# A change to a kernel

A Trainium2 kernel in raw Bass. Each change is traced through the code before it is run; then its result is given, and at the end why.

## The inputs

The reference program's inputs, by name, type and shape:

~~~text
L0_attn_x: float32 [8, 1024, 256]
L0_attn_w_qkva: float32 [768, 256]
L0_attn_gamma: float32 [256]
L0_ffn_router_w: float32 [256, 8]
L0_ffn_w0_kernel: float32 [8, 256, 1368]
L0_ffn_w1_kernel: float32 [8, 256, 1368]
L0_ffn_wo_kernel: float32 [8, 1368, 256]
~~~

## The kernel

This version passes the check below. Parts that the changes do not touch are left out, as marked.

~~~python
from contextlib import ExitStack
import numpy as np
import concourse.bass as bass
from concourse import mybir
F32 = mybir.dt.float32
F32R = mybir.dt.float32r
BF16 = mybir.dt.bfloat16
I32 = mybir.dt.int32
ALU = mybir.AluOpType
ACT = mybir.ActivationFunctionType
AXX = mybir.AxisListType.X
P = 128
PREPARE = (5, 7)
LN_EPS = 1e-5
NORM_MIN = 1e-12
SCATTER_SPLIT = 2
FREE_MUL = 2
FREE_DOWN = 3
FREE_ROWS = 2
class Turn:
    def __init__(self, value):
        self.value = value
    def plus(self, n):
        return Turn(self.value + n)
    @property
    def parity(self):
        return self.value % 2
def wait(eng, sem, turn, per, more):
    if turn.value * per + more > 0:
        eng.wait_ge(sem, turn.value * per + more)
class Chain:
    def __init__(self, eng, sem, per):
        self.eng, self.sem, self.per = eng, sem, per
    def begin(self, turn, done=0):
        self.turn, self.n = turn, done
    def link(self, instruction):
        self.n += 1
        instruction.then_inc(self.sem, 1)
        wait(self.eng, self.sem, self.turn, self.per, self.n)
    def end(self):
        assert self.n == self.per, (self.n, self.per)
def lines(ap):
    return ap.rearrange("p (i q c) -> p q i c", q=4, c=4)
def build(nc, x_in, w_qkva, gamma_in, router_in, w0_in, w1_in, wo_in, out):
    G, S, D = x_in.shape
    E, _, H = w0_in.shape
    CAP = (2 * S // E + 3) // 4 * 4
    KD = D // P
    TILES = S // P
    HT = TILES // 2
    T = HT * P
    NCH = 3 * D // P
    HC = -(-H // P)
    HLAST = H - (HC - 1) * P
    REC = 8
    GT1, GT2, EX1, TOK, SRC = range(5)
    ESLOTS = G * CAP
    NSLOT = E * ESLOTS
    FT = ESLOTS // T
    FJ = T // P
    NTOK = G * S
    UCOL = 2 * KD * P
    WCOL = UCOL + D
    STAGES = 4
    XSLOTS = 3
    XG = TILES * D
    LEAD = 96
    AHEAD = 12
    assert (G, KD, TILES, FT, T, FJ) == (8, 2, 8, 4, 512, 4) and E * 16 <= P
    slots = nc.dram_tensor("slots", [NSLOT + 4 * S, REC], F32, kind="Internal").ap()
    x2_rows = [nc.dram_tensor(f"x2_rows{t}", [2 * S + 1, D], F32, kind="Internal").ap() for t in range(FT)]
    out_rows = out.rearrange("g s c -> (g s) c")
    with ExitStack() as ctx:
        def sb(name, shape, dt=F32):
            return ctx.enter_context(nc.sbuf_tensor(name, shape, dt))
        def sem(name):
            return ctx.enter_context(nc.semaphore(name))
# ... lines 78 to 82 left out
        def ahead(name):
            sb(name + "_lead", [P, P - AHEAD - 4])
            tile = sb(name, [P, 2 * KD * T + 8], F32R)[:, 4:4 + 2 * KD * T]
            sb(name + "_tail", [P, AHEAD - 4])
            return tile.rearrange("p (b k t) -> p b k t", b=2, k=KD)
# ... lines 88 to 100 left out
        hlo = sb("hlo", [P, 3, T], F32R)
        ident = sb("ident", [P, P])
        before = sb("before", [P, P], BF16)
        ones = sb("ones", [P, P], BF16)
# ... lines 105 to 135 left out
        sloti = sb("sloti", [P, 2, 2, TILES], I32)
        part = sb("part", [P, FJ, D])
        gsel = sb("gsel", [P, 2, FJ])
        gslot = sb("gslot", [P, 2, FJ])
# ... lines 140 to 147 left out
        bank = [ctx.enter_context(nc.psum_tensor(f"bank{i}", [P, 512], F32)) for i in range(8)]
        tA = bank[0:2]
        pa, pkv, pq = bank[2], bank[3], bank[4]
        tC = bank[5:7]
        lg = bank[7][:, 0:TILES * E]
        cum = bank[7][:, 128:128 + 2 * (TILES + 1) * E].rearrange("p (k t e) -> p k t e", k=2, e=E)
        tot = cum[:, 0, TILES, :]
        tr = bank[0]
        yb = [bank[4], bank[1], bank[5], bank[7]]
        def in_drain(e, t):
            return e == 0 and t < 2
        KEPT = range(5, HC)
        SPARE = {5: 0, 6: 1, 7: 2}
        assert (HC, KEPT[-1], UCOL) == (11, 10, T)
        def final(e, t):
            return e == E - 1 and t == FT - 1
        def h_high(e, t, hc):
            if final(e, t) and hc in SPARE:
                return whi[:, SPARE[hc], :]
            return hhi[:, hc % 3, :]
        def h_low(e, t, hc):
            if final(e, t) and hc in SPARE:
                return wlo[:, SPARE[hc], :]
            return hlo[:, hc % 3, :]
        def up_gate(e, t, hc):
            return bank[2] if (HC * t + hc) % 2 == 0 or in_drain(e, t) else bank[6]
        def up_value(e, t, hc):
            return bank[3]
        def y_half(e, t, j):
            if in_drain(e, t):
                return yb[j // 2][:, (j % 2) * D:(j % 2 + 1) * D]
            return yb[j][:, 0:D]
        def bank_user(e, t, hc):
            c = HC * t + hc
            return c - 1 if in_drain(e, t) or (e, t, hc) == (0, 2, 0) else c - 2
# ... lines 183 to 190 left out
        wq_t = sem("wq_t")
        wq_hi = sem("wq_hi")
        wq_lo = sem("wq_lo")
        consts_raw = sem("consts_raw")
        stats_chain1 = sem("stats_chain1")
# ... lines 196 to 203 left out
        t1 = sem("t1")
        split_hi = sem("split_hi")
        split_lo = sem("split_lo")
        a_done = sem("a_done")
        kv_done = sem("kv_done")
        q_done = sem("q_done")
        sig_done = sem("sig_done")
# ... lines 211 to 253 left out
        def xslot(g, h, j, n=1):
            at = (g.value % XSLOTS) * XG + (h * HT + j) * D
            return xring[:, bass.ds(at, n * D)]
        def pipeline(stage_fn):
            for i in range(-2, G):
                stage_fn(Turn(i))
        before_last, last_group = Turn(G - 2), Turn(G - 1)
        SCATTERED = 16 * 2 * HT
        def wait_scattered(eng, g, h):
            if g.value >= 2:
                eng.wait_ge(scattered[h][g.parity], SCATTERED * (g.value // 2))
        def live(i, ahead):
            return 0 <= i.value + ahead < G
        def experts(eng, fn):
            for e in range(E):
                fn(e, e == E - 1)
        def weight_loads(sync, e, hc):
            n = P if hc < HC - 1 else HLAST
            c = slice(hc * P, hc * P + n)
            s = hc % STAGES
            for k, w in enumerate((w0_in, w1_in)):
                src = w[bass.ds(e, 1), :, c].rearrange("o (k p) h -> p (o k) h", p=P)
                dst = stage[:, s, k * KD * P:(k + 1) * KD * P].rearrange("p (k h) -> p k h", k=KD)[:, :, 0:n]
                sync.dma_start(dst, src).then_inc(w_staged[s], 16)
            sync.dma_start(stage[0:n, s, 2 * KD * P:WCOL],
                           wo_in[bass.ds(e, 1), c, :].rearrange("o h m -> h (o m)")).then_inc(w_staged[s], 16)
# ... lines 280 to 282 left out
        def staged(eng, e, hc):
            s = hc % STAGES
            eng.wait_ge(w_staged[s], 48 * per_stage[s] * e + 48 * (hc // STAGES + 1))
        def chunk_before(hc):
            return hc - STAGES if hc >= STAGES else max(c for c in range(HC) if c % STAGES == hc) - HC
        @block.sync
        def _(sync):
            def ring_half(g, h):
                at = (g.value % XSLOTS) * XG + h * HT * D
                return xring[:, bass.ds(at, HT * D)].rearrange("p (j c) -> p j c", j=HT)
            def load_x(g, h):
                if g.value >= XSLOTS:
                    wait(sync, x1_stored[h], g, 16, -16 * (XSLOTS - 1))
                    wait(sync, norm2, g, 2, -2 * XSLOTS + h + 1)
                wait(sync, x_loaded[h], g, 16, 0)
                sync.dma_start(
                    ring_half(g, h),
                    x_in[bass.ds(g.value, 1), h * T:(h + 1) * T, :].rearrange("o (j p) c -> p (o j) c", p=P),
                ).then_inc(x_loaded[h], 16)
            def store_x1(g, h):
                wait(sync, x1_done, g, 2, h + 1)
                wait(sync, x1_stored[h], g, 16, 0)
                sync.dma_start(
                    out[bass.ds(g.value, 1), h * T:(h + 1) * T, :].rearrange("o (j p) c -> p (o j) c", p=P),
                    ring_half(g, h),
                ).then_inc(x1_stored[h], 16)
            def first_weights(a, b):
                for hc in range(a, b):
                    sync.wait_ge(w_split0, chunk_before(hc) + 1)
                    weight_loads(sync, 0, hc)
            def store_x2(g, h):
                wait(sync, norm2, g, 2, h + 1)
                wait(sync, x2_stored[h], g, 16, 0)
                at = g.parity * S + h * T
                sync.dma_start(x2_rows[g.value // 2][at:at + T, :].rearrange("(j p) c -> p j c", p=P),
                               rows[:, g.parity, h * HT:(h + 1) * HT, :]).then_inc(x2_stored[h], 16)
            def empty_slots():
                tile_slots = slots[0:NSLOT, :].rearrange("(e t p j) c -> t p e (j c)", e=E, t=FT, j=FJ)
                for t in range(FT):
                    src = fill[:, t // 2, :, :].rearrange("p j c -> p (j c)")
                    sync.dma_start(tile_slots[t], src.unsqueeze(1).to_broadcast([P, E, FJ * REC])).then_inc(emptied, 16)
                    sync.dma_start(x2_rows[t][2 * S:2 * S + 1, :].rearrange("o (p c) -> p (o c)", p=P),
                                   zero[:, :]).then_inc(emptied, 16)
# ... lines 326 to 339 left out
            def step(i):
                for h in range(2):
                    store_x1(i.plus(-1), h)
                    store_x2(i.plus(-1), h)
                    if i.value + 2 < G:
                        load_x(i.plus(2), h)
            def load_records(e, t):
                if e == 0:
                    for h in range(2):
                        for p in range(2):
                            sync.wait_ge(scattered[h][p], SCATTERED * (t + 1))
                else:
                    sync.wait_ge(rows_free, FT * (e - 1) + t + 1 + FREE_ROWS)
                src = slots[0:NSLOT, :].rearrange("(e s) c -> e s c", e=E)[bass.ds(e, 1), t * T:(t + 1) * T, :]
                sync.dma_start(slot_records[:, t], src.rearrange("o (p j) c -> p (o j) c", p=P)).then_inc(
                    records_loaded[t], 16)
# ... lines 356 to 372 left out
            def expert(e, last):
                for t in range(FT):
                    if e > 0 and t == 0:
                        load_records(e, FT - 1)
                    elif t > 0 and not last:
                        load_records(e + 1, t - 1)
                    if t == FT - 1 and not last:
                        for hc in range(HC):
                            sync.wait_ge(w_split, HC * e + HC + chunk_before(hc) + 1)
                            weight_loads(sync, e + 1, hc)
            experts(sync, expert)
        @block.gpsimd
        def _(pool):
            pool.sem_inc(rows_free, FREE_ROWS)
            pool.memset(ident[:, :], 0.0).then_inc(consts_raw, 1)
            pool.memset(before[:, :], 1.0).then_inc(consts_raw, 1)
            pool.wait_ge(consts_raw, 2)
            pool.affine_select(out=ident[:, :], in_=ident[:, :], compare_op=ALU.not_equal, fill=1.0, base=0,
                               pattern=[[-1, P]], channel_multiplier=1)
            pool.affine_select(out=before[:, :], in_=before[:, :], compare_op=ALU.is_gt, fill=0.0, base=0,
# ... lines 393 to 412 left out
            def powers1(g):
                if g.value == 0:
                    for h in range(2):
                        pool.wait_ge(stats1, h + 1)
                        pool.tensor_tensor(sc1[:, 0, h, :], ve1[:, h, :], halves[:, h, :], ALU.pow).then_inc(pow1, 1)
                    return
                wait(pool, stats1, g, 1, 2)
                flat = [a.rearrange("p h j -> p (h j)") for a in (sc1[:, g.parity], ve1[:, :, :], halves[:, :, :])]
                pool.tensor_tensor(flat[0], flat[1], flat[2], ALU.pow).then_inc(pow1, 1)
            def powers2(g, h):
                wait(pool, stats2, g, 2, h + 1)
                pool.tensor_tensor(sc2[:, h, :], ve2[:, h, :], halves[:, 0, :], ALU.pow).then_inc(pow2, 1)
            def scatter(g, a, b):
                if a == 0:
                    pool.wait_ge(emptied, 16 * 2 * FT)
                    wait(pool, routed, g, 1, 1)
                for t in range(a, b):
                    for k in range(2):
                        pool.indirect_dma_start(
                            slots[:, :], bass.IndirectOffsetOnAxis(sloti[:, g.parity, k, t:t + 1], 0),
                            records[:, g.parity, t, :], None).then_inc(scattered[t // HT][g.parity], 16)
            def gather(e, t):
                n, p = FT * e + t, t % 2
                pool.wait_ge(records_loaded[t], 16 * (e + 1))
                if e == 0:
                    for h in range(2):
                        pool.wait_ge(x2_stored[h], 16 * 2 * (t + 1))
                if n >= 2:
                    pool.wait_ge(ft, KD * (n - 1))
                for j in range(FJ):
                    idx = slot_records[:, t, j, SRC:SRC + 1].bitcast(I32)
                    pool.indirect_dma_start(rows2[:, p, j, :], None, x2_rows[t][:, :],
                                            bass.IndirectOffsetOnAxis(idx, 0)).then_inc(rows_loaded[p], 16)
# ... lines 446 to 491 left out
        def _(act):
            act.sem_inc(y_read, FJ)
            act.wait_ge(consts_made, 1)
            act.activation(nb2[:, 0, 0:1], halves[:, 0, 0:1], ACT.Sigmoid)
            def sigmoid(g, h, ch):
                wait(act, a_done, g, 4, 2 * h + ch + 1)
                act.activation(sig[:, ch, :], pa[:, :], ACT.Sigmoid).then_inc(sig_done, 1)
            def normalise1(g, h):
                if g.value == 0:
                    act.wait_ge(fac1, h + 1)
                else:
                    wait(act, fac1, g, 1, 2)
                wait(act, t1, g, 2, h)
                for j in range(HT):
                    last = act.activation(xn[:, j, :], xslot(g, h, j), ACT.Identity,
                                          bias=nb1[:, g.parity, h, j:j + 1], scale=sc1[:, g.parity, h, j:j + 1])
                last.then_inc(norm1, 1)
            def split1(g, h):
                if g.value == 0:
                    act.wait_ge(consts_loaded, 32)
                wait(act, t1, g, 2, h + 1)
                for k in range(KD):
                    act.activation(xThi[:, h, k, :], tA[k][:, :], ACT.Copy, scale=gamma[:, k:k + 1]).then_inc(split_hi, 1)
            def normalise2(g, h):
                wait(act, fac2, g, 2, h + 1)
                wait(act, x2_stored[h], g, 16, -16)
                wait(act, t2, g, 2, h - 3)
                for j in range(HT):
                    last = act.activation(rows[:, g.parity, h * HT + j, :], xslot(g, h, j), ACT.Identity,
                                          bias=nb2[:, h, j:j + 1], scale=sc2[:, h, j:j + 1])
                last.then_inc(norm2, 1)
            def read_t2(g, h):
                wait(act, t2, g, 2, h + 1)
                wait(act, logits, g, 2, h)
                for k in range(KD):
                    act.activation(x2nT[:, k, :], tC[k][:, :], ACT.Copy).then_inc(x2nT_done, 1)
            def exponent(g):
                wait(act, shifted, g, 1, 1)
                act.activation(ex[:, :, :], dl[:, :, :], ACT.Exp).then_inc(exps, 1)
            def projection_weights():
                act.wait_ge(wq_t, 1)
                for k in range(KD):
                    for a, b in ((0, 512), (512, NCH * P)):
                        act.activation(wThi[:, k, a:b], bank[2 + 2 * k + a // 512][:, 0:b - a],
                                       ACT.Copy).then_inc(wq_hi, 1)
            def first_weights(hc):
                staged(act, 0, hc)
                act.activation(whi[:, hc, :], stage[:, hc % STAGES, 0:UCOL], ACT.Copy)
                act.activation(wo[:, hc, 0, :], stage[:, hc % STAGES, UCOL:WCOL], ACT.Copy).then_inc(w_hi0, 1)
            def prepare(e, t, k):
                act.wait_ge(ft, KD * FT * e + KD * t + k + 1)
                act.activation(xThi[:, t % 2, k, :], tr[:, :], ACT.Copy).then_inc(fx_hi, 1)
# ... lines 544 to 599 left out
            def next_weights(e, hc):
                staged(act, e + 1, hc)
                act.wait_ge(down, HC * FT * e + HC * (FT - 1) + hc + 1 + FREE_DOWN)
                act.activation(whi[:, hc, :], stage[:, hc % STAGES, 0:UCOL], ACT.Copy)
                act.activation(wo[:, hc, 0, :], stage[:, hc % STAGES, UCOL:WCOL], ACT.Copy).then_inc(w_hi, 1)
            def expert(e, last):
                for t in range(FT):
# ... lines 607 to 635 left out
                    for j in range(FJ):
# ... lines 637 to 648 left out
                        else:
                            act.activation(part[:, j, :], yb[j][:, D:2 * D], ACT.Copy,
                                           scale=gslot[:, t % 2, j:j + 1]).then_inc(part_done, 1)
            experts(act, expert)
        @block.vector
        def _(dve):
# ... lines 655 to 659 left out
            MIN_VAR = LN_EPS * NORM_MIN ** 2 / D
            def statistics1(g, h, a=0, b=HT):
                wait(dve, x_loaded[h], g, 16, 16)
                for j in range(a, b):
                    last = dve.bn_stats(st1[:, h, j, :], xslot(g, h, j))
                if b == HT:
                    last.then_inc(stats_chain1, 1)
            def spread1(g, h):
                wait(dve, stats_chain1, g, 4, 2 * h + 1)
                for j in range(HT):
                    last = dve.bn_aggr(mv1[:, h, j, :], st1[:, h, j, :])
                last.then_inc(stats_chain1, 1)
            def variance1(g):
                wait(dve, stats_chain1, g, 4, 4)
                dve.tensor_scalar(ve1[:, :, :], mv1[:, :, :, 1], MIN_VAR, None, ALU.max).then_inc(stats1, 1)
            def factors1(g):
                wait(dve, pow1, g, 1, 2)
                dve.scalar_tensor_tensor(out=nb1[:, g.parity], in0=mv1[:, :, :, 0], scalar=-1.0, in1=sc1[:, g.parity],
                                         op0=ALU.mult, op1=ALU.mult).then_inc(fac1, 1)
            def variance_first(h):
                dve.wait_ge(stats_chain1, 2 * h + 2)
                dve.tensor_scalar(ve1[:, h, :], mv1[:, h, :, 1], MIN_VAR, None, ALU.max).then_inc(stats1, 1)
            def factors_first(h):
                dve.wait_ge(pow1, h + 1)
                dve.scalar_tensor_tensor(out=nb1[:, 0, h, :], in0=mv1[:, h, :, 0], scalar=-1.0, in1=sc1[:, 0, h, :],
                                         op0=ALU.mult, op1=ALU.mult).then_inc(fac1, 1)
            def split1(g, h, k):
                wait(dve, split_hi, g, 4, 2 * h + k + 1)
                dve.scalar_tensor_tensor(out=xTlo[:, h, k, :], in0=tA[k][:, :], scalar=gamma[:, k:k + 1],
                                         in1=xThi[:, h, k, :].bitcast(F32), op0=ALU.mult,
                                         op1=ALU.subtract).then_inc(split_lo, 1)
            def scan(g, h, ch):
                n = 2 * h + ch + 1
                wait(dve, sig_done, g, 4, n)
                wait(dve, kv_done, g, 4, n)
                dve.tensor_tensor_scan(y[:, h, ch, :], sig[:, ch, :], pkv[:, :],
                                       0.0 if h == 0 else y[:, 0, ch, T - 1:T], ALU.mult, ALU.add).then_inc(scan_done, 1)
            def outputs(g, h, ch):
                n = 2 * h + ch + 1
                wait(dve, scan_done, g, 4, n)
                wait(dve, q_done, g, 4, n)
                wait(dve, back, g, 2, h - 1)
                dve.tensor_tensor(z[:, h, ch, :], pq[:, :], y[:, h, ch, :], ALU.mult).then_inc(z_done, 1)
            def residual(g, h, m):
                wait(dve, back, g, 2, h + 1)
                at = xslot(g, h, 2 * m, 2)
                ins = dve.tensor_tensor(at, at, tC[m][:, :], ALU.add)
                if m == 1:
                    ins.then_inc(x1_done, 1)
            def statistics2(g, h, j):
                if j == 0:
                    wait(dve, x1_done, g, 2, h + 1)
                ins = dve.bn_stats(st2[:, h, j, :], xslot(g, h, j))
                if j == HT - 1:
                    ins.then_inc(stats_chain2, 1)
            def spread2(g, h):
                wait(dve, stats_chain2, g, 4, 2 * h + 1)
                for j in range(HT):
                    last = dve.bn_aggr(mv2[:, h, j, :], st2[:, h, j, :])
                last.then_inc(stats_chain2, 1)
            def variance2(g, h):
                wait(dve, stats_chain2, g, 4, 2 * h + 2)
                dve.tensor_scalar(ve2[:, h, :], mv2[:, h, :, 1], LN_EPS, None, ALU.add).then_inc(stats2, 1)
            def factors2(g, h):
                wait(dve, pow2, g, 2, h + 1)
                dve.scalar_tensor_tensor(out=nb2[:, h, :], in0=mv2[:, h, :, 0], scalar=-1.0, in1=sc2[:, h, :],
                                         op0=ALU.mult, op1=ALU.mult).then_inc(fac2, 1)
            def over_experts(ap):
                return ap.unsqueeze(2).to_broadcast([P, TILES, E])
            def flat(ap):
                return ap.rearrange("p t e -> p (t e)")
# ... lines 731 to 733 left out
            def choose(g, a, b):
                for n in range(a, b):
                    choice(g, n)
# ... lines 737 to 773 left out
            def place(g, a, b):
                for n in range(a, b):
                    placing(g, n)
# ... lines 777 to 824 left out
            def projection_weights():
                for k in range(KD):
                    for m, (a, b) in enumerate(((0, 512), (512, NCH * P))):
                        dve.wait_ge(wq_hi, 2 * k + m + 1)
                        dve.tensor_tensor(wTlo[:, k, a:b], bank[2 + 2 * k + m][:, 0:b - a],
                                          wThi[:, k, a:b].bitcast(F32), ALU.subtract).then_inc(wq_lo, 1)
            def gates(e, t):
                dve.wait_ge(records_loaded[t], 16 * (e + 1))
                record = slot_records[:, t]
                dve.scalar_tensor_tensor(out=gsel[:, 0, :], in0=record[:, :, EX1], scalar=expert_no[:, :],
                                         in1=record[:, :, GT1], op0=ALU.is_equal, op1=ALU.mult)
                in_gate.begin(Turn(e), t)
                in_gate.link(dve.scalar_tensor_tensor(out=gsel[:, 1, :], in0=record[:, :, EX1],
                                                      scalar=expert_no[:, :], in1=record[:, :, GT2],
                                                      op0=ALU.not_equal, op1=ALU.mult))
                dve.tensor_tensor(gslot[:, t % 2, :], gsel[:, 0, :], gsel[:, 1, :], ALU.add).then_inc(gate_done, 1)
            def prepare(e, t, k):
                p = t % 2
                dve.wait_ge(fx_hi, KD * FT * e + KD * t + k + 1)
                dve.tensor_tensor(xTlo[:, p, k, :], tr[:, :], xThi[:, p, k, :].bitcast(F32),
                                  ALU.subtract).then_inc(fx_lo, 1)
            def first_weights(hc):
                dve.wait_ge(w_hi0, hc + 1)
                dve.tensor_tensor(wlo[:, hc, :], stage[:, hc % STAGES, 0:UCOL], whi[:, hc, :].bitcast(F32),
                                   ALU.subtract)
                dve.tensor_tensor(wo[:, hc, 1, :], stage[:, hc % STAGES, UCOL:WCOL], wo[:, hc, 0, :].bitcast(F32),
                                   ALU.subtract).then_inc(w_split0, 1)
# ... lines 852 to 866 left out
            def step(i):
                S, A, B, C, Dg = (live(i, n) for n in (2, 1, 0, -1, -2))
                first, ahead, back1, back2 = i.plus(2), i.plus(1), i.plus(-1), i.plus(-2)
                if C:
                    residual(back1, 0, 0)
                    residual(back1, 0, 1)
                if A:
                    statistics1(ahead, 1)
                    spread1(ahead, 1)
                    variance1(ahead)
                if C:
                    for j in range(HT):
                        statistics2(back1, 0, j)
                    spread2(back1, 0)
                    variance2(back1, 0)
                if Dg:
                    choose(back2, 0, 2)
                scan(i, 0, 0)
                if i.value == G - 1:
                    outputs(i, 0, 0)
                if C:
                    factors2(back1, 0)
                if A:
                    factors1(ahead)
                if i.value < G - 1:
                    outputs(i, 0, 0)
                if Dg:
                    choose(back2, 2, 3)
                split1(i, 1, 0)
                if Dg:
                    choose(back2, 3, 4)
                split1(i, 1, 1)
                if Dg:
                    choose(back2, 4, 5)
                scan(i, 0, 1)
                if Dg:
                    choose(back2, 5, 6)
                outputs(i, 0, 1)
                if Dg:
                    choose(back2, 6, 7)
                if C:
                    residual(back1, 1, 0)
                if Dg:
                    choose(back2, 7, 8)
                if C:
                    residual(back1, 1, 1)
                if Dg:
                    choose(back2, 8, 9)
                for j in range(HT):
                    if C:
                        statistics2(back1, 1, j)
                    if Dg:
                        choose(back2, 9 + j, 10 + j)
                if C:
                    spread2(back1, 1)
                if Dg:
                    choose(back2, 13, 14)
                if C:
                    variance2(back1, 1)
                if Dg:
                    choose(back2, 14, 16)
                scan(i, 1, 0)
                if Dg:
                    place(back2, 0, 4)
                outputs(i, 1, 0)
                if C:
                    factors2(back1, 1)
                if Dg:
                    place(back2, 4, 5)
                if A:
                    split1(ahead, 0, 0)
                if Dg:
                    place(back2, 5, 7)
                if A:
                    split1(ahead, 0, 1)
                if i.value == G - 1:
                    gates(0, 0)
                    prepare(0, 0, 0)
                if Dg:
                    place(back2, 7, 8)
                if S:
                    statistics1(first, 0, 0, 2)
                if Dg:
                    place(back2, 8, 9)
                if S:
                    statistics1(first, 0, 2, HT)
                if Dg:
                    place(back2, 9, 12)
                if S:
                    spread1(first, 0)
                scan(i, 1, 1)
                for hc in first_chunks.get(i.value - 1, ()):
                    first_weights(hc)
                if i.value == G - 1:
                    prepare(0, 0, 1)
                outputs(i, 1, 1)
            first_steps()
            for i in range(G):
                step(Turn(i))
            def drain(t, hc):
                if (t, hc) == (0, 0):
                    choose(before_last, 0, 2)
                if (t, hc) == (0, 2):
                    residual(last_group, 0, 0)
                    choose(before_last, 2, 3)
                    residual(last_group, 0, 1)
                    choose(before_last, 3, 4)
                if (t, hc) == (0, 3):
                    for j in range(HT):
                        statistics2(last_group, 0, j)
                        if j < HT - 1:
                            choose(before_last, 4 + j, 5 + j)
                if (t, hc) == (0, 4):
                    spread2(last_group, 0)
                    choose(before_last, 7, 8)
                    variance2(last_group, 0)
                    residual(last_group, 1, 0)
                    choose(before_last, 8, 9)
                    residual(last_group, 1, 1)
                if (t, hc) == (0, 5):
                    choose(before_last, 9, 10)
                if (t, hc) == (0, 6):
                    factors2(last_group, 0)
                    for j in range(HT):
                        statistics2(last_group, 1, j)
                        if j < HT - 1:
                            choose(before_last, 10 + j, 11 + j)
                if (t, hc) == (0, 7):
                    spread2(last_group, 1)
                    choose(before_last, 13, 14)
                    variance2(last_group, 1)
                if (t, hc) == (0, 8):
                    choose(before_last, 14, 16)
                    factors2(last_group, 1)
                if (t, hc) == (0, 9):
                    place(before_last, 0, 4)
                if (t, hc) == (0, 10):
                    place(before_last, 4, 12)
                if (t, hc) == (1, 0):
                    choose(last_group, 0, 2)
                if (t, hc) == (1, 2):
                    choose(last_group, 2, 7)
                if (t, hc) == (1, 3):
                    choose(last_group, 7, 12)
                if (t, hc) == (1, 4):
                    choose(last_group, 12, 16)
                if (t, hc) == (1, 6):
                    place(last_group, 0, 6)
                if (t, hc) == (1, 7):
                    place(last_group, 6, 12)
            def rows_out(e, t):
                dve.wait_ge(rows_free, FT * e + t + 1)
                for j in range(FJ):
                    dve.wait_ge(part_done, FJ * (FT * e + t - 2) + j + 1)
                    dve.scalar_tensor_tensor(out=ysb[:, t % 2, j, :], in0=y_half(e, t, j),
                                             scalar=gslot[:, t % 2, j:j + 1], in1=part[:, j, :],
                                             op0=ALU.mult, op1=ALU.add).then_inc(y_read, 1)
            def next_weights(e, hc):
                dve.wait_ge(w_hi, HC * e + hc + 1)
                dve.tensor_tensor(wlo[:, hc, :], stage[:, hc % STAGES, 0:UCOL], whi[:, hc, :].bitcast(F32),
                                  ALU.subtract)
                dve.tensor_tensor(wo[:, hc, 1, :], stage[:, hc % STAGES, UCOL:WCOL], wo[:, hc, 0, :].bitcast(F32),
                                  ALU.subtract).then_inc(w_split, 1)
            def expert(e, last):
                for t in range(FT):
                    fetch = t == FT - 1 and not last
                    for hc in range(HC):
                        n = P if hc < HC - 1 else HLAST
                        c = HC * t + hc
                        dve.wait_ge(gelu_done, HC * FT * e + c + 1)
                        dve.wait_ge(up1, HC * FT * e + c + 1)
                        dve.tensor_tensor(hf[0:n, hc % 2, :], up_value(e, t, hc)[0:n, :], gel[0:n, hc % 2, :],
                                          ALU.mult).then_inc(mul_done, 1)
                        dve.wait_ge(h_hi, HC * FT * e + c + 1)
                        dve.tensor_tensor(h_low(e, t, hc)[0:n, :], hf[0:n, hc % 2, :], h_high(e, t, hc)[0:n, :].bitcast(F32),
                                          ALU.subtract).then_inc(h_lo, 1)
                        if e == 0:
                            drain(t, hc)
                        if hc == PREPARE[0] and t < FT - 1:
                            gates(e, t + 1)
                        elif hc == PREPARE[0] and not last:
                            in_gate.begin(Turn(e), FT)
                            in_gate.link(dve.tensor_scalar(expert_no[:, :], expert_no[:, :], 1.0, None, ALU.add))
                            gates(e + 1, 0)
                        if hc in PREPARE and (t < FT - 1 or not last):
                            prepare(*(e, t + 1) if t < FT - 1 else (e + 1, 0), PREPARE.index(hc))
                        if fetch and hc >= 3:
                            next_weights(e, hc - 3)
                        if e > 0 and t == 0 and hc < 3:
                            next_weights(e - 1, HC - 3 + hc)
                    if not (in_drain(e, t) or final(e, t)):
                        rows_out(e, t)
            experts(dve, expert)
        @block.tensor
        def _(pe):
            pe.sem_inc(down, FREE_DOWN)
            pe.wait_ge(consts_made, 1)
            PARTS = ((0, 0), (0, 1), (1, 0))
            def third(g, h, ch, part):
                n = 2 * h + ch
                if (g.value, n, part) == (0, 0, "a"):
                    pe.wait_ge(wq_lo, 2 * KD)
                wait(pe, split_lo, g, 4, 2 * h + 2)
                if part == "a":
                    wait(pe, sig_done, g, 4, n)
                    project(pa, 2, h, ch).then_inc(a_done, 1)
                elif part == "kv":
                    wait(pe, scan_done, g, 4, n)
                    project(pkv, 1, h, ch).then_inc(kv_done, 1)
                else:
                    wait(pe, z_done, g, 4, n)
                    project(pq, 0, h, ch).then_inc(q_done, 1)
            def project(dst, which, h, ch):
                cols = slice((which * KD + ch) * P, (which * KD + ch + 1) * P)
                for m, (wp, xp) in enumerate(PARTS):
                    for k in range(KD):
                        last = pe.matmul(lines(dst[:, :]), (wThi, wTlo)[wp][:, k, cols],
                                         lines((xThi, xTlo)[xp][:, h, k, :]),
                                         start=m == 0 and k == 0, stop=m == 2 and k == KD - 1)
                return last
            def transpose1(g, h):
                wait(pe, norm1, g, 2, h + 1)
                wait(pe, split_lo, g, 4, 2 * h)
                for j in range(HT):
                    for k in range(KD):
                        last = pe.transpose(tA[k][:, j * P:(j + 1) * P], xn[:, j, k * P:(k + 1) * P], ident[:, :])
                last.then_inc(t1, 1)
            def transpose_back(g, h):
                wait(pe, z_done, g, 4, 2 * h + 2)
                if h == 0:
                    wait(pe, x2nT_done, g, 4, 0)
                else:
                    wait(pe, x1_done, g, 2, 1)
                for j in range(HT):
                    for k in range(KD):
                        at = (j % 2) * D + k * P
                        last = pe.transpose(tC[j // 2][:, at:at + P], z[:, h, k, j * P:(j + 1) * P], ident[:, :])
                last.then_inc(back, 1)
            def transpose2(g, h):
                wait(pe, norm2, g, 2, h + 1)
                if h == 0:
                    wait(pe, x1_done, g, 2, 2)
                else:
                    wait(pe, x2nT_done, g, 4, 2)
                for j in range(HT):
                    for k in range(KD):
                        last = pe.transpose(tC[k][:, j * P:(j + 1) * P], rows[:, g.parity, h * HT + j, k * P:(k + 1) * P], ident[:, :])
                last.then_inc(t2, 1)
            def route(g, h):
                wait(pe, x2nT_done, g, 4, 2 * h + 2)
                if (g.value, h) == (0, 0):
                    pe.wait_ge(consts_loaded, 32)
                wait(pe, cum_read, g, 1, 0)
                for j in range(HT):
                    for k in range(KD):
                        at = (h * HT + j) * E
                        last = pe.matmul(lg[:, at:at + E], x2nT[:, k, j * P:(j + 1) * P], router[:, k, :],
                                         start=k == 0, stop=k == KD - 1)
                last.then_inc(logits, 1)
            def count(g):
                wait(pe, masks, g, 1, 1)
                pe.matmul(cum, before[:, :], mask[:, :, :, :], start=True, stop=False)
                for t in range(TILES):
                    rest = TILES - t
                    last = pe.matmul(cum[:, :, t + 1:TILES + 1, :], ones[:, :],
                                     mask[:, :, t:t + 1, :].to_broadcast([P, 2, rest, E]),
                                     start=False, stop=t == TILES - 1)
                last.then_inc(counted, 1)
            pe.wait_ge(wq_loaded, 16)
            for k in range(KD):
                for c in range(NCH):
                    last = pe.transpose(bank[2 + 2 * k + c // 4][:, (c % 4) * P:(c % 4 + 1) * P],
                                        wraw[:, c, k * P:(k + 1) * P], ident[:, :])
            last.then_inc(wq_t, 1)
            def prepare(e, t, k):
                p = t % 2
                if k == 0:
                    pe.wait_ge(rows_loaded[p], 16 * FJ * (FT // 2 * e + t // 2 + 1))
                else:
                    pe.wait_ge(fx_lo, KD * FT * e + KD * t + k)
                for j in range(FJ):
                    last = pe.transpose(tr[:, j * P:(j + 1) * P], rows2[:, p, j, k * P:(k + 1) * P], ident[:, :])
                last.then_inc(ft, 1)
            def step(i):
                A, B, C, Dg = live(i, 1), live(i, 0), live(i, -1), live(i, -2)
                if i.value == -1:
                    transpose1(Turn(0), 0)
                    return
                if not B:
                    return
                if C:
                    transpose_back(i.plus(-1), 0)
                third(i, 0, 0, "kv")
                transpose1(i, 1)
                third(i, 0, 0, "a")
                if Dg:
                    route(i.plus(-2), 1)
                third(i, 0, 0, "q")
                third(i, 0, 1, "a")
                if C:
                    transpose_back(i.plus(-1), 1)
                third(i, 0, 1, "kv")
                third(i, 0, 1, "q")
                third(i, 1, 0, "a")
                third(i, 1, 0, "kv")
                if A:
                    transpose1(i.plus(1), 0)
                if i.value == G - 1:
                    wait(pe, split_lo, i, 4, 4)
                    prepare(0, 0, 0)
                third(i, 1, 0, "q")
                if C:
                    transpose2(i.plus(-1), 0)
                if Dg:
                    count(i.plus(-2))
                third(i, 1, 1, "a")
                if C:
                    route(i.plus(-1), 0)
                third(i, 1, 1, "kv")
                if i.value == G - 1:
                    prepare(0, 0, 1)
                if C:
                    transpose2(i.plus(-1), 1)
                third(i, 1, 1, "q")
            pipeline(step)
            def drain(t, hc):
                if (t, hc) == (0, 0):
                    route(before_last, 1)
                if (t, hc) == (0, 1):
                    transpose_back(last_group, 0)
                if (t, hc) == (0, 3):
                    transpose_back(last_group, 1)
                if (t, hc) == (0, 8):
                    transpose2(last_group, 0)
                if (t, hc) == (0, 9):
                    count(before_last)
                if (t, hc) == (0, 10):
                    route(last_group, 0)
                    transpose2(last_group, 1)
                if (t, hc) == (1, 0):
                    route(last_group, 1)
                if (t, hc) == (1, 5):
                    count(last_group)
            pe.wait_ge(w_split0, HC)
            def up_chunk(e, t, hc):
                c = HC * t + hc
                if t == 0:
                    pe.wait_ge(w_split, HC * e + hc + 1)
                if hc == 0:
                    pe.wait_ge(fx_lo, KD * FT * e + KD * (t + 1))
                user = bank_user(e, t, hc)
                if HC * FT * e + user + 1 > 0:
                    pe.wait_ge(gelu_done, HC * FT * e + user + 1)
                else:
                    pe.wait_ge(sig_done, 4 * G)
                if (e, t, hc) == (0, 2, 1):
                    pe.wait_ge(x2nT_done, 4 * G)
                for m, (wp, xp) in enumerate(PARTS):
                    for k in range(KD):
                        at = k * P
                        last = pe.matmul(lines(up_gate(e, t, hc)[:, :]), (whi, wlo)[wp][:, hc, at:at + P],
                                         lines((xThi, xTlo)[xp][:, t % 2, k, :]),
                                         start=m == 0 and k == 0, stop=m == 2 and k == KD - 1)
                last.then_inc(up0, 1)
                if (e, t, hc) == (0, 0, 0):
                    pe.wait_ge(scan_done, 4 * G)
                else:
                    pe.wait_ge(mul_done, HC * FT * e + c + FREE_MUL)
                for m, (wp, xp) in enumerate(PARTS):
                    for k in range(KD):
                        at = (KD + k) * P
                        last = pe.matmul(lines(up_value(e, t, hc)[:, :]), (whi, wlo)[wp][:, hc, at:at + P],
                                         lines((xThi, xTlo)[xp][:, t % 2, k, :]),
                                         start=m == 0 and k == 0, stop=m == 2 and k == KD - 1)
                last.then_inc(up1, 1)
            def down_block(e, t, hc, j):
                n = P if hc < HC - 1 else HLAST
                high, low = (h(e, t, hc)[0:n, j * P:(j + 1) * P] for h in (h_high, h_low))
                end = hc == HC - 1
                if in_drain(e, t) or final(e, t):
                    pe.matmul(lines(y_half(e, t, j)), high, lines(wo[0:n, hc, 0, :]),
                              start=hc == 0 and (final(e, t) or j % 2 == 0), stop=False, skip_group_check=True)
                    pe.matmul(lines(y_half(e, t, j)), high, lines(wo[0:n, hc, 1, :]),
                              start=False, stop=False, skip_group_check=True)
                else:
                    pe.matmul(lines(yb[j][:, :]), high, lines(wo[0:n, hc, :, :].rearrange("p s c -> p (s c)")),
                              start=hc == 0, stop=end, skip_group_check=True)
                return pe.matmul(lines(y_half(e, t, j)), low, lines(wo[0:n, hc, 0, :]),
                                 start=False, stop=end, skip_group_check=True)
            def down_chunk(e, t, hc):
                pe.wait_ge(h_lo, HC * FT * e + HC * t + hc + 1)
                if hc == 0:
                    pe.wait_ge(y_read, FT * FJ * e + FJ * t + FJ)
                if (e, t, hc) == (0, 0, 0):
                    pe.wait_ge(z_done, 4 * G)
                if (e, t, hc) == (0, 2, 0):
                    pe.wait_ge(cum_read, G)
                for j in range(FJ):
                    last = down_block(e, t, hc, j)
                    if hc == HC - 1 and j < FJ - 1:
                        last.then_inc(rows_done, 1)
                last.then_inc(down, 1)
            def down_rows():
                e, t = E - 1, FT - 1
                done = HC * FT * e + HC * t
                pe.wait_ge(h_lo, done + HC - 1)
                for j, chunks in ((0, KEPT[:-1]), (1, KEPT[:3])):
                    for hc in chunks:
                        down_block(e, t, hc, j)
                pe.wait_ge(h_lo, done + HC)
                for j, chunks in enumerate((KEPT[-1:], KEPT[3:], KEPT, KEPT)):
                    for hc in chunks:
                        last = down_block(e, t, hc, j)
                    last.then_inc(final_rows, 1)
            def expert(e, last):
                for t in range(FT):
                    for hc in range(HC):
                        up_chunk(e, t, hc)
                        if hc in PREPARE and (t < FT - 1 or not last):
                            prepare(*(e, t + 1) if t < FT - 1 else (e + 1, 0), PREPARE.index(hc))
                        if e == 0:
                            drain(t, hc)
                        if hc >= 2 and not (final(e, t) and hc - 2 in KEPT):
                            down_chunk(e, t, hc - 2)
                    if final(e, t):
                        down_rows()
                    else:
                        for hc in range(HC - 2, HC):
                            down_chunk(e, t, hc)
            experts(pe, expert)
    return nc
_INS = ["L0_attn_x", "L0_attn_w_qkva", "L0_attn_gamma", "L0_ffn_router_w", "L0_ffn_w0_kernel", "L0_ffn_w1_kernel",
        "L0_ffn_wo_kernel"]
def kernel(**inputs):
    import numpy as _np
    import concourse.bacc as _bacc
    from concourse import mybir as _mybir
    from concourse.bass_utils import run_bass_kernel_spmd as _run
    nc = _bacc.Bacc("TRN2", target_bir_lowering=False, num_devices=1)
    arrays, args = {}, []
    for name in _INS:
        a = _np.ascontiguousarray(inputs[name])
        arrays[f"in_{name}"] = a
        args.append(nc.dram_tensor(f"in_{name}", a.shape, _mybir.dt.from_np(a.dtype), kind="ExternalInput").ap())
    out = nc.dram_tensor("out_0", arrays["in_L0_attn_x"].shape, F32, kind="ExternalOutput").ap()
    build(nc, *args, out)
    r = _run(nc, [arrays], core_ids=[0])
    return r.results[0]["out_0"]
~~~

## The check

Each version is built for the chip and then run in the instruction-level simulator with its race detector on. The run must end, and the outputs must be finite and agree with the reference within bounds. A version can fail by a data race, a semaphore race, a deadlock, NaN or inf, wrong values, a read of memory that it has not written, or a refusal by the build. The simulator fills memory that was never written with NaN and refuses most reads of bytes that still belong to an earlier tile.

## Change 1, to the kernel above

~~~diff
--- before.py
+++ after.py
@@ -1064,8 +1064,14 @@
             PARTS = ((0, 0), (0, 1), (1, 0))
             def third(g, h, ch, part):
                 n = 2 * h + ch
-                if (g.value, n, part) == (0, 0, "a"):
+                if (g.value, n, part) == (0, 0, "kv"):
+                    pe.wait_ge(wq_hi, 2 * KD)
+                    pe.wait_ge(split_hi, 2)
+                    project(pkv, 1, 0, 0, (0, 1))
                     pe.wait_ge(wq_lo, 2 * KD)
+                    pe.wait_ge(split_lo, 2)
+                    project(pkv, 1, 0, 0, (1, 3)).then_inc(kv_done, 1)
+                    return
                 wait(pe, split_lo, g, 4, 2 * h + 2)
                 if part == "a":
                     wait(pe, sig_done, g, 4, n)
@@ -1076,9 +1082,10 @@
                 else:
                     wait(pe, z_done, g, 4, n)
                     project(pq, 0, h, ch).then_inc(q_done, 1)
-            def project(dst, which, h, ch):
+            def project(dst, which, h, ch, parts=(0, 3)):
                 cols = slice((which * KD + ch) * P, (which * KD + ch + 1) * P)
-                for m, (wp, xp) in enumerate(PARTS):
+                for m in range(*parts):
+                    wp, xp = PARTS[m]
                     for k in range(KD):
                         last = pe.matmul(lines(dst[:, :]), (wThi, wTlo)[wp][:, k, cols],
                                          lines((xThi, xTlo)[xp][:, h, k, :]),
@@ -1151,6 +1158,8 @@
                 A, B, C, Dg = live(i, 1), live(i, 0), live(i, -1), live(i, -2)
                 if i.value == -1:
                     transpose1(Turn(0), 0)
+                    for n in range(12):
+                        pe.transpose(bank[7][:, 0:P], ident[:, :], ident[:, :])
                     return
                 if not B:
                     return
~~~

### Trace

1. The diff, hunk by hunk.
- Hunk 1, `third`: the special case moves from `(0, 0, "a")` to `(0, 0, "kv")`. It waits `wq_hi >= 4` and `split_hi >= 2`, runs the hi×hi part into `pkv` (`bank[3]`), waits `wq_lo >= 4` and `split_lo >= 2`, runs the other two parts, increments `kv_done` and returns.
- Hunk 2, `project`: a `parts` range; `start` and `stop` unchanged.
- Hunk 3, `step(-1)`: 12 transposes of `ident` into `bank[7][:, 0:128]` after `transpose1(Turn(0), 0)`, with no wait and no increment.

2. Order on TensorE. The weight transposes come first: NCH = 3·256/128 = 6, target `bank[2 + 2*k + c // 4]`. For k=0, c=0..3 go to `bank[2]` and c=4,5 to `bank[3]` columns 0:256. For k=1 they go to `bank[4]` and `bank[5]`. `step(-2)` returns at `if not B`. `step(-1)` issues `transpose1(0,0)` into banks 0 and 1, then the 12 new transposes. In `step(0)` C is false, so `third(i, 0, 0, "kv")` is the first projection, ahead of "a".

3. Who reads `bank[3]` at the start? ScalarE `projection_weights` reads `bank[2 + 2 * k + a // 512][:, 0:b - a]` and increments `wq_hi`: 1 for bank 2, 2 for bank 3, 3 for bank 4, 4 for bank 5. VectorE `projection_weights` waits `wq_hi >= 2*k+m+1` and reads `bank[2 + 2 * k + m][:, 0:b - a]`. For k=0, m=1 that is `bank[3][:, 0:256]`, after `wq_hi >= 2`; it writes `wTlo[:, 0, 512:768]` and brings `wq_lo` to 2.

4. What holds back the new first write to `pkv`? The call `project(pkv, 1, 0, 0, (0, 1))` runs m=0, k=0,1, and writes all 512 columns of `bank[3]`, with `start` on k=0. The two waits in front of it are `wq_hi >= 4` and `split_hi >= 2`. Both semaphores are incremented by ScalarE activations only. `wq_hi >= 4` covers the ScalarE read of `bank[3]`. Neither says that VectorE has finished its subtraction from `bank[3]`, which `wq_lo >= 2` reports; `pe.wait_ge(wq_lo, 2 * KD)` now stands after these two matmuls.

5. Is there an indirect order from the VectorE read to that matmul? Earlier TensorE waits: `consts_made`, `wq_loaded`, `norm1 >= 1` (the `split_lo` wait in `transpose1(0,0)` is 0 and skipped). `norm1` follows `fac1 >= 1` from VectorE `factors_first(0)`. `split_hi` follows `consts_loaded` and `t1 >= 1`. `wq_hi` follows `wq_t`. No printed link passes through `wq_lo`. The place of VectorE's `projection_weights` call relative to `factors_first(0)` lies in `first_steps`, which is left out. By the printed lines no semaphore attached to the `bank[3]` read is waited on before the write, so unless `factors_first(0)` comes after that read, the write and the read are unordered.

6. What the old code had at this place. The old "kv" branch waited `split_lo >= 2` (`wait(pe, split_lo, g, 4, 2 * h + 2)`) before any matmul, and `scan_done >= 0` was skipped. `split_lo` is a VectorE increment, so the old write to `bank[3]` stood behind a VectorE completion. The new first part waits for nothing that VectorE raises after ScalarE's split. It depends on ScalarE alone, which is the purpose of the change: start before the low halves exist. The one VectorE-side guard in front of the first `pkv` write is the one that was moved.

7. Consequence. The Trainium skill, in "PSUM — Partial Sum Buffer", states that a TensorE write and a VectorE read in one bank and quadrant at once collide, with no arbitration by the hardware. Here they also share bytes: columns 0:256 on all 128 partitions. If the matmul lands first, `wTlo[:, 0, 512:768]` is computed from projection output and not from the weights. When `wq_hi` reaches 4, VectorE still has at least the bank 5 subtraction to do, and it may be as far back as bank 2. This is a write-after-read with nothing ordering it.

8. Operands of the first part. `cols` = (1·2+0)·128 = 256:384. `wThi[:, k, 256:384]` is written at `wq_hi` 1 and 3, covered by 4. `xThi[:, 0, k, :]` is written by `split1(0,0)` at `split_hi` 1 and 2, covered by 2. These reads are sound.

9. Second part, `(1, 3)`. m=1 reads `wThi` and `xTlo` (needs `split_lo >= 2`), m=2 reads `wTlo` and `xThi` (needs `wq_lo`, 4 waited). `start` is false throughout and `stop` falls on m=2, k=1. No other matmul touches `bank[3]` between the two parts, so the accumulation group is the same six matmuls as before, and `kv_done` still rises by one.

10. The removed wait in "a". `third(0,0,0,"a")` writes `pa` = `bank[2]` and reads `wTlo[:, k, 512:640]`. The `wq_lo >= 4` wait now sits earlier in the same TensorE stream, in "kv", so it still precedes "a" and also "q" into `bank[4]`. `transpose1(0, 1)` keeps its waits `norm1 >= 2` and `split_lo >= 2`. Nothing is lost here.

11. The 12 transposes. `ident` is read after `pe.wait_ge(consts_made, 1)`, as in the weight transposes. Input [128,128] fp32 from SBUF, output 128 fp32 columns of one bank: a legal shape, the same form as the others. `bank[7]` holds `lg` (columns from 0) and `cum` (from 128); its first other writer is `route(0, 0)` in `step(1)`, also on TensorE, with `start=k == 0`. The Trainium skill, in "TensorE: Matmul & The Clock Gate", states that matmuls start and end in program order, so the repeated writes and the later `route` are ordered. The first other-engine access to `bank[7]` in the printed code comes after `logits`. That access is closed.

12. Deadlock? `wq_hi` reaches 4 after `wq_t`, `split_hi` reaches 2 after `t1 >= 1`, both raised by TensorE before "kv". The waits on `wq_lo >= 4` now precede `kv_done` = 1, which VectorE's `scan(0,0,0)` needs in `step(0)`; no `projection_weights` call appears in the printed VectorE `step`, and `scan(0,0,0)` also needs `sig_done`, hence `a_done`, which already stood behind `wq_lo >= 4`. No new cycle forms. All counts per group are unchanged.

13. Weighing. One fault stands: the early matmuls into `bank[3]` against VectorE's read of `bank[3][:, 0:256]` in `projection_weights`, with `wq_lo` waited only afterwards. Wrong values in `wTlo` would follow only on some schedules and later; the missing order itself is met first, at the first projection of group 0. The forecast is a data race on PSUM `bank[3]`.

Verdict before the run: it fails with a data race (chance of passing: 30 in 100).

### Result

The version failed with a data race.

~~~text
PsumBankConflict: PSUM bank conflict (core 0): PE WRITE(bank3) and the earlier DVE READ(bank3) both use PSUM bank 3, partitions 0-31, and nothing orders them: the earlier instruction is DVE instruction #21 and engine PE is only synchronized with DVE instructions through #10.
Prior Instruction I-5127 : DVE TensorTensor wait:S[wq_hi]>=2 out=[dt.float32r@wTlo_set+512:[[1536, 128], [1, 256]]] in=[dt.float32@bank3_set:[[512, 128], [1, 256]], dt.float32@wThi_set+512:[[1536, 128], [1, 256]]] op=AluOpType.subtract  update:S[wq_lo]++1
Current Instruction I-8936 :  PE Matmult wait:S[split_hi]>=2 out=[dt.float32@bank3_set:[[512, 128], [4, 4], [16, 32], [1, 4]]] in=[dt.float32r@xThi_set+4:[[2056, 128], [4, 4], [16, 32], [1, 4]], dt.float32r@wThi_set+256:[[1536, 128], [1, 128]]] start_tensor_calc=True stop_tensor_calc=False tile_size=(128, 128) tile_position=(0, 0) 
~~~

## Trying a fix

Steps 4 and 5 found this: the PE write to bank3 waits only for split_hi and wq_hi, while DVE #21, the subtraction that raises wq_lo to 2, still reads it. PE is synchronized with DVE only through #10. A repair can wait for wq_lo >= 2 before the first project.

~~~diff
--- before.py
+++ after.py
@@ -1068,4 +1068,5 @@
                     pe.wait_ge(wq_hi, 2 * KD)
                     pe.wait_ge(split_hi, 2)
+                    pe.wait_ge(wq_lo, 2)
                     project(pkv, 1, 0, 0, (0, 1))
                     pe.wait_ge(wq_lo, 2 * KD)
~~~

The second wq_lo increment belongs to the subtraction from bank3, so the write now follows that read, and the high part can still start before wq_lo reaches 4 or split_lo reaches 2. No deadlock is added: TensorE signals nothing between this wait and the existing wait for wq_lo >= 4. Banks 2 and 4 are first reused after that wait. The remaining risk is a second fault hidden by the first, perhaps at the 12 transposes into bank7; it is small. Chance of passing: 92 in 100.

The patched version passed the check.

The run confirms that `pe.wait_ge(wq_lo, 2)` cures the conflict on `bank3` and that the check finds no second fault behind it; the patched version was not run on a chip. It adds no more order than needed. Given up is a start of the first part before VectorE has read banks 2 and 3. It may still precede the subtractions from banks 4 and 5; whether it does depends also on the order of calls in `first_steps`, which is left out. The printed lines show no other place to mend.

## Why change 1 failed

The deciding rule is in the message and in the Trainium skill, "PSUM — Partial Sum Buffer": two engines on one bank and quadrant need a semaphore between them. Before the change, the wait for `split_lo` stood here; it likely covered the read through VectorE's order in the left-out `first_steps`. On a chip, by that page, an overlap raises `PSUM_COLLISION` and readers mostly get wrong data; a write ahead of the read would corrupt `wTlo[:, 0, 512:768]` (not run).

The trace in hindsight. Step 4 decided it: it saw that both waits before the first `pkv` write come from ScalarE. Step 3 named the exact read. Step 5 left open whether `first_steps`, which is left out, gave an indirect order through `fac1` and `norm1`; the message settles that it does not. Step 6 rested on left-out lines for what `split_lo` covered in the old code, and step 12 for the place of VectorE's `projection_weights` call. The patched version keeps the 12 transposes of step 11.

To carry over. When a matmul is moved ahead of a wait so that it starts earlier, list every other engine that may still read or write its destination PSUM bank, and check that the matmul's write is ordered after each such access, by a wait on a semaphore raised by that access or by a later completion that implies it. Waits that cover the matmul's own inputs need not cover that.
